# A change to a kernel

A Trainium2 kernel in Tile for eight cores. Each change is traced through the code before it is run; then its result is given, and at the end why.

## The inputs

From the reference program:

~~~python
kernel_name = 'mk_prb_d2_jaxref_r8_2739e7'
~~~

The reference program's inputs, by name, type and shape, before any split over the cores:

~~~text
L0_attn_hidden_states: bfloat16 [4, 512, 256]
L0_attn_w_qkv: bfloat16 [768, 256]
L0_attn_b_qkv: bfloat16 [768]
L0_attn_w_out: bfloat16 [256, 256]
L0_attn_b_out: bfloat16 [256]
L0_ffn_gate_weight: bfloat16 [16, 256]
L0_ffn_w_gate: bfloat16 [16, 256, 176]
L0_ffn_w_up: bfloat16 [16, 256, 176]
L0_ffn_w_down: bfloat16 [16, 176, 256]
L0_ffn_ws_gate: bfloat16 [256, 352]
L0_ffn_ws_up: bfloat16 [256, 352]
L0_ffn_ws_down: bfloat16 [352, 256]
L1_attn_w_qkv: bfloat16 [384, 256]
L1_attn_b_qkv: bfloat16 [384]
L1_attn_w_out: bfloat16 [256, 256]
L1_attn_b_out: bfloat16 [256]
L1_ffn_W1: bfloat16 [7, 256, 256]
L1_ffn_Wg: bfloat16 [7, 256, 256]
L1_ffn_W2: bfloat16 [7, 256, 256]
L1_ffn_Ws1: bfloat16 [256, 256]
L1_ffn_Wsg: bfloat16 [256, 256]
L1_ffn_Ws2: bfloat16 [256, 256]
L1_ffn_gate_w: bfloat16 [256, 7]
L1_ffn_gate_b: bfloat16 [7]
L1_ffn_biases: bfloat16 [7]
~~~

## The kernel

This version passes the check below. Parts that the changes do not touch are left out, as marked.

~~~python
from contextlib import ExitStack
import concourse.bass as bass
from concourse import mybir
from concourse.libnrt import (
    PhysicalAddress,
    get_dma_mask_from_physical,
    logical_to_physical_core_id,
)
# ... lines 9 to 14 stand in the diff
AX = mybir.AxisListType
# ... lines 16 to 22 stand in the diff
    phys = logical_to_physical_core_id(arm.logical - arm.logical % 8 + rank)
    pa = PhysicalAddress.from_phys(phys)
    return pa, get_dma_mask_from_physical(arm.pa.phys, phys)
def kernel(tc, ins, outs):
    with ExitStack() as es:
        _build(tc, ins, outs, es)
def _build(tc, ins, outs, es):
    nc = tc.nc
    cst = es.enter_context(tc.sbuf_pool(name="cst", bufs=1))
    wk = es.enter_context(tc.sbuf_pool(name="wk", bufs=2))
    ps = es.enter_context(tc.psum_pool(name="ps", bufs=1))
    es.enter_context(tc.manual_schedule(engines={ET.PE, ET.DVE, ET.Activation}))
    def st(shape, dt, name):
        return cst.tile(shape, dt, name=name, tag=name)
    def psum_t(shape, dt=F32):
        return ps.tile(shape, dt, name="pt", tag="t", bufs=1)
    def psum_m(shape, dt=F32):
        return ps.tile(shape, dt, name="pm", tag="m", bufs=1)
    def psum_b(shape, dt=F32):
        return ps.tile(shape, dt, name="pb", tag="accb", bufs=1)
    def psum_s(shape, dt=F32):
        return ps.tile(shape, dt, name="pss", tag="s", bufs=2)
    mm = nc.tensor.matmul
    peer = st([128, 2, 2, 128], F16, "peer")
    gat = st([128, 7, 2, 256], BF16, "gat")
    cc = es.enter_context(tc.collective(replica_groups=GROUPS, shared_outs=[peer[:], gat[:]], sems=3))
    recv0, recv1, rv = cc.sems
    dr = es.enter_context(tc.tile_pool(name="dr", bufs=1, space=bass.MemoryType.DRAM))
    V, S, G, T = nc.vector, nc.scalar, nc.gpsimd, nc.tensor
# ... lines 52 to 54 left out
    for i, off in ((0, half * 256), (1, 256 - half * 256)):
        nc.sync.dma_start(
            out=xa[:, 2 * i : 2 * i + 2, :],
            in_=x_in[0, bass.ds(off, 256), :].rearrange("(t p) h -> p t h", p=128),
        )
    wq0 = st([128, 6, 256], BF16, "wq0")
    S.dma_start(out=wq0[:], in_=ins["L0_attn_w_qkv"].rearrange("(c p) h -> p c h", p=128))
    b0row = st([128, 128], BF16, "b0row")
    V.memset(b0row[:], 0.0)
    S.dma_start(out=b0row[0:6, :], in_=ins["L0_attn_b_qkv"].rearrange("(c p) -> c p", p=128))
# ... lines 65 to 67 left out
    nc.sync.dma_start(out=wsg[:], in_=ins["L0_ffn_ws_gate"].rearrange("(k p) f -> p k f", p=128))
    nc.sync.dma_start(out=wsu[:], in_=ins["L0_ffn_ws_up"].rearrange("(k p) f -> p k f", p=128))
    gw0 = st([16, 256], BF16, "gw0")
    nc.sync.dma_start(out=gw0[:], in_=ins["L0_ffn_gate_weight"][:, :])
    wo0 = st([128, 2, 256], BF16, "wo0")
# ... lines 73 to 80 stand in the diff
    cb = (0, 4, 11, 16, 22)
    for i in range(4):
        e0, e1 = eb[i : i + 2]
        for dst, name in ((wg, "L0_ffn_w_gate"), (wu, "L0_ffn_w_up")):
            for k in range(2):
                nc.sync.dma_start(
                    out=dst[:, k, e0:e1, :],
# ... lines 88 to 99 left out
    w1o = st([128, 2, 256], BF16, "w1o")
    nc.sync.dma_start(out=w1o[:], in_=ins["L1_attn_w_out"].rearrange("(c p) h -> p c h", p=128))
# ... lines 102 to 122 left out
    for dst, name in ((W1, "L1_ffn_Ws1"), (Wg, "L1_ffn_Wsg"), (W2, "L1_ffn_Ws2")):
        nc.sync.dma_start(out=dst[:, 7, :, :], in_=ins[name].rearrange("(k p) f -> p k f", p=128))
    for dst, name in ((W1, "L1_ffn_W1"), (Wg, "L1_ffn_Wg"), (W2, "L1_ffn_W2")):
        nc.sync.dma_start(out=dst[:, 0:7, :, :], in_=ins[name].rearrange("e (k p) f -> p e k f", p=128))
    nc.sync.dma_start(out=bo1[:], in_=ins["L1_attn_b_out"][:].partition_broadcast(128))
    id32 = st([128, 128], F32, "id32")
    id16 = st([128, 128], F16, "id16")
    idb = st([128, 128], BF16, "idb")
    idm = st([128, 128], BF16, "idm")
    for t, v in ((id16, 1.0), (idb, 1.0), (id32, 1.0), (idm, 1.0 / 64)):
        G.memset(t[:], 0.0)
# ... lines 134 to 141 stand in the diff
    Wz1 = st([128, 2, 128], BF16, "Wz1")
    V.memset(Wz1[:], 0.0)
    sel = st([128, 2816], F16, "sel")
    for lo, hi in ((0, 768), (768, 1792), (1792, 2816)):
        v = sel[:, lo:hi]
        G.memset(v, 1.0)
        G.affine_select(
            out=v, in_=v, compare_op=ALU.is_ge, fill=0.0, base=lo, pattern=[[1, hi - lo]], channel_multiplier=-176
        )
        G.affine_select(
            out=v, in_=v, compare_op=ALU.is_ge, fill=0.0, base=175 - lo, pattern=[[-1, hi - lo]],
# ... lines 153 to 157 left out
    bd = st([128, 4, 32], BF16, "bd")
    bdsel = st([128, 4, 32], BF16, "bdsel")
    G.memset(bdsel[:], 0.0)
    for r in range(4):
        G.memset(bdsel[32 * r : 32 * r + 1, r, :], 1.0)
    offc = st([128, 1], F32, "offc")
    mpad = [st([128, 4, 128], BF16, f"mpad{i}") for i in range(2)]
    for t in mpad:
        G.memset(t[:], 0.0)
    wqp = st([128, 2, 8, 128], BF16, "wqp")
# ... lines 168 to 179 stand in the diff
    xn32 = st([128, 2, 256], F32, "xn32")
    xnT = st([128, 2, 512], F16, "xnT")
    xnT32 = st([128, 2, 256], F32, "xnT32")
    A = st([128, 2, 256], F16, "A")
    woT = st([128, 2, 256], BF16, "woT")
    M0 = st([128, 2, 256], F16, "M0")
# ... lines 186 to 189 left out
    tmpT = st([128, 2, 256], F16, "tmpT")
    xr = st([128, 2, 256], F32, "xr")
    stt = [st([128, 2, 6], F32, f"stt{i}") for i in range(2)]
    mv = [st([128, 2, 2], F32, f"mv{i}") for i in range(2)]
    rs = [st([128, 2], F32, f"rs{i}") for i in range(2)]
    nmr = st([128, 2], F32, "nmr")
    pa = psum_m([128, 2, 256])
    for h1 in range(2):
        for o in range(2):
            mm(pa[:, h1, :], wq0[:, o, 128 * h1 : 128 * h1 + 128], wq0[:, 2 + o, :], start=o == 0, stop=o == 1)
    pb0 = psum_b([128, 6])
    mm(pb0[:], b0row[:], idb[:, 0:6], start=True, stop=True)
    bn(xa, 0, stt[0], 0)
# ... lines 203 to 213 stand in the diff
    V.tensor_copy(b0c[:], pb0[:])
    for t in range(2):
        S.activation(xn32[:, t, :], xa[:, t, :], ACTF.Identity, bias=nmr[:, t : t + 1], scale=rs[0][:, t : t + 1])
# ... lines 217 to 223 stand in the diff
        for t in range(2):
            for k in range(2):
                T.transpose(pt[:, k, t, :], xn[:, 2 * hv + t, 128 * k : 128 * k + 128], id16[:])
        V.tensor_copy(xnT[:, :, 256 * hv : 256 * hv + 256], pt[:].rearrange("p k t c -> p k (t c)"))
    def transpose2(dst, src, psum, cp):
        pt = psum([128, 2, 2, 128], BF16)
        for oc in range(2):
            for k in range(2):
                T.transpose(pt[:, k, oc, :], src[:, oc, 128 * k : 128 * k + 128], idb[:])
        cp(dst[:], pt[:].rearrange("p k o c -> p k (o c)"))
    x_transposes(0)
    pkb = psum_b([128, 2])
    for h2 in range(2):
        for o in range(2):
            mm(pkb[:, h2 : h2 + 1], wq0[:, 2 + o, 128 * h2 : 128 * h2 + 128], b0c[:, o : o + 1], start=o == 0, stop=o == 1)
    V.tensor_scalar(kb[:], pkb[:], 1.0 / 16, None, ALU.mult)
    ptm = psum_m([128, 2, 256])
# ... lines 241 to 247 stand in the diff
        V.tensor_scalar(tmpT[:, h2, :], ptm[:, h2, :], 1.0 / 16, kb[:, h2 : h2 + 1], ALU.mult, ALU.add)
    x_transposes(1)
    def gate_w():
        pt = psum_t([128, 2, 128])
        for qt in range(2):
            mm(pt[:, qt, :], Wz[:, qt, :], id16[:], start=True, stop=True)
        V.tensor_copy(WT0[:], pt[:].rearrange("p q c -> p (q c)"))
    def m0_mm():
        pm_ = psum_t([128, 2, 256])
        for h1 in range(2):
            for o in range(2):
                mm(pm_[:, h1, :], wq0[:, 4 + o, 128 * h1 : 128 * h1 + 128], woT[:, o, :], start=o == 0, stop=o == 1)
        S.copy(M0[:], pm_[:])
    def rb_mm():
        pb = psum_t([128, 256])
        for o in range(2):
            mm(pb[:], b0c[:, 4 + o : 5 + o].to_broadcast([128, 128]), woT[:, o, :], start=o == 0, stop=o == 1)
        V.tensor_tensor(rb0[:], pb[:], bo0[:], ALU.add)
        for t in range(2):
            G.tensor_tensor(xr[:, t, :], xa[:, t, :], rb0[:], ALU.add)
    PT0 = st([128, 4, 256], F16, "PT0")
    ctxT0 = st([128, 2, 256], F16, "ctxT0")
    def pt_trans(qt):
        pt = psum_t([128, 4, 128], F16)
        for kt in range(4):
            T.transpose(pt[:, kt, :], P0[:, qt, 128 * kt : 128 * kt + 128], id16[:])
        S.copy(PT0[:, :, 128 * qt : 128 * qt + 128], pt[:])
    def ctx_mm():
        pt = psum_t([128, 2, 256])
        for h in range(2):
            for kt in range(4):
                mm(pt[:, h, :], xn[:, kt, 128 * h : 128 * h + 128], PT0[:, kt, :], start=kt == 0, stop=kt == 3)
        S.copy(ctxT0[:], pt[:])
    def up_mm(s, wgate, wup, cols, rhs, tok):
        for which, w in ((0, wgate), (1, wup)):
# ... lines 283 to 290 stand in the diff
    def acc_of(qt):
        if acc0[qt] is None:
            acc0[qt] = ps.tile([128, 256], F32, name=f"acc0{qt}", tag=("acc", "accb")[qt], bufs=1)
        return acc0[qt]
    def att_out():
        for qt in range(2):
            for h in range(2):
                mm(acc_of(qt)[:], ctxT0[:, h, 128 * qt : 128 * qt + 128], M0[:, h, :],
                   start=not st0[qt], stop=False, skip_group_check=True)
                st0[qt] = True
    def up0(i):
        s = psum_s([128, 2, 2, 256])
# ... lines 303 to 305 left out
        else:
            c = 256 * (i - 2)
            cols = [(c, 128), (c + 128, 128)]
            wa, wb_ = (lambda k, c, n: wgf[:, k, c : c + n]), (lambda k, c, n: wuf[:, k, c : c + n])
        up_mm(s, wa, wb_, cols, lambda k: xnT[:, k, 0:256], slice(0, 256))
        n, nn = cols[0][1], len(cols)
        if i < 2:
            sl = wk.tile([128, 2, 256], F32, name="sl2", tag="e1th", bufs=2)
            S.activation(sl[0:n, 0:nn, :], s[0:n, 0, 0:nn, :], ACTF.Tanh, scale=0.5)
        else:
            sl = wk.tile([128, 2, 256], F16, name="sl", tag="e0sl", bufs=3)
            S.activation(sl[0:n, 0:nn, :], s[0:n, 0, 0:nn, :], ACTF.Silu)
        pairs[i] = (s, sl, n, nn)
    def t0(i):
        s, sl, n, nn = pairs[i]
        t = wk.tile([128, 2, 256], F16, name="tt", tag="e0tt", bufs=5)
        if i < 2:
            w = wk.tile([128, 2, 256], F32, name="w2", tag="e1w", bufs=2)
            V.scalar_tensor_tensor(
                w[0:n, 0:nn, :], sl[0:n, 0:nn, :], 1.0, s[0:n, 0, 0:nn, :], ALU.add, ALU.mult
            )
            sl = w
        V.tensor_tensor(t[0:n, 0:nn, :], s[0:n, 1, 0:nn, :], sl[0:n, 0:nn, :], ALU.mult)
        pairs[i] = t
    def wb0(i):
        wb = psum_m([128, 2, 256])
        for ci in range(2):
            c = 256 * (i - 2) + 128 * ci
            mm(wb[:, ci, :], sel[:, c : c + 128], WT0[:], start=True, stop=True)
        a = wk.tile([128, 2, 256], F16, name="aa", tag="e0aa", bufs=11)
        V.tensor_tensor(a[:], wb[:], pairs[i][:], ALU.mult)
        pairs[i] = a
    def down0(i, qt, last=False):
        if i == 0:
            ch = [(wsd[:, 0, :], 128), (wsd[:, 1, :], 128)]
        elif i == 1:
# ... lines 342 to 344 left out
        for ci, (w, n) in enumerate(ch):
            mm(acc_of(qt)[:], pairs[i][0:n, ci, 128 * qt : 128 * qt + 128], w,
               start=not st0[qt], stop=last and ci == len(ch) - 1, skip_group_check=True)
            st0[qt] = True
# ... lines 349 to 355 stand in the diff
        for k in range(2):
            for oc in range(3):
                T.transpose(pt[:, k, oc, :], w1q[:, oc, 128 * k : 128 * k + 128], idb[:])
        for k in range(2):
            for a in range(2):
                S.copy(
# ... lines 362 to 364 left out
            S.copy(
                wkp[:, k, :, :].rearrange("p a (r e) -> p a r e", r=4)[:, :, :, 0:8],
                pt[:, k, 2, 0:64].rearrange("p (a r d) -> p a r d", a=2, r=4),
            )
        S.copy(wv1[:], pt[:, :, 2, 64:128])
    def prep_b():
        pt = psum_t([128, 10])
        mm(pt[:], brow[:].rearrange("p r e -> p (r e)"), idb[:, 0:10], start=True, stop=True)
        V.tensor_copy(bq1[:], pt[:, 0:8])
        V.scalar_tensor_tensor(bk1[:], col8[:].to_broadcast([128, 2]), 64.0, pt[:, 8:10], ALU.mult, ALU.add)
        V.tensor_copy(gw1f[:], gw1[:])
        V.tensor_scalar(offc[:], col8[:], -OFF * 8.0 ** 0.5 / 64, None, ALU.mult)
        G.tensor_scalar(W2[:, 7, :, :], W2[:, 7, :, :], 0.5, None, ALU.mult)
    def prep_bd():
        pt = psum_t([128, 128])
        mm(pt[:], ones8[:], bdsel[:].rearrange("p r e -> p (r e)"), start=True, stop=True)
        V.tensor_copy(bd[:].rearrange("p r e -> p (r e)"), pt[:])
# ... lines 382 to 384 left out
    pg = psum_t([128, 2, 16], BF16)
    for k in range(2):
        T.transpose(pg[:, k, :], gw0[:, 128 * k : 128 * k + 128], idb[0:16, 0:16])
    V.tensor_copy(gT0[:], pg[:])
    p32 = psum_m([128, 2, 2, 128], F32)
    for t in range(2):
        for k in range(2):
            T.transpose(p32[:, k, t, :], xn32[:, t, 128 * k : 128 * k + 128], id32[:])
    S.copy(xnT32[:], p32[:].rearrange("p k t c -> p k (t c)"))
    P0 = st([128, 2, 512], F16, "P0")
    nm0 = st([128, 2], F32, "nm0")
    sm0 = st([128, 2], F32, "sm0")
    psc = [psum_b([128, 512]), psum_t([128, 512])]
    for qt in range(2):
# ... lines 399 to 401 left out
    for qt in range(2):
        V.tensor_reduce(nm0[:, qt : qt + 1], psc[qt][:], AX.X, ALU.max, negate=True)
        S.activation(P0[:, qt, :], psc[qt][:], ACTF.Exp, bias=nm0[:, qt : qt + 1], accum_out=sm0[:, qt : qt + 1])
    plg = psum_m([128, 2, 16])
    for qt in range(2):
        for k in range(2):
            mm(plg[:, qt, :], xnT32[:, k, 128 * qt : 128 * qt + 128], gT0[:, k, :], start=k == 0, stop=k == 1)
# ... lines 409 to 414 left out
    WT0 = st([128, 256], F16, "WT0")
    V.tensor_copy(lg0[:], plg[:])
    for qt in range(2):
        V.max(mx0[:, qt, :], lg0[:, qt, :])
    V.tensor_scalar(ng0[:], mx0[:, :, 0], -1.0, None, ALU.mult)
    for qt in range(2):
        S.activation(ex0[:, qt, :], lg0[:, qt, :], ACTF.Exp, bias=ng0[:, qt : qt + 1], accum_out=sg0[:, qt : qt + 1])
    S.preload_act_table(ACTF.Silu)
    V.reciprocal(sm0[:], sm0[:])
    for qt in range(2):
        V.tensor_scalar(P0[:, qt, :], P0[:, qt, :], sm0[:, qt : qt + 1], None, ALU.mult)
    V.reciprocal(sg0[:], sg0[:])
    for qt in range(2):
        V.scalar_tensor_tensor(Wt0[:, qt, :], lg0[:, qt, :], mx0[:, qt, 3:4], ex0[:, qt, :], ALU.is_ge, ALU.mult)
        V.tensor_scalar(Wz[:, qt, 0:16], Wt0[:, qt, :], sg0[:, qt : qt + 1], None, ALU.mult)
    NP = 13
    HOLD = 6
    def prep_sd():
        G.tensor_scalar(wsd[:, 0:2, :], wsd[:, 0:2, :], 0.5, None, ALU.mult)
        G.tensor_scalar(wsd[0:96, 2, :], wsd[0:96, 2, :], 0.5, None, ALU.mult)
    prep_sd()
    extra = {
        2: [lambda: transpose2(woT, wo0, psum_b, S.copy)],
        3: [gate_w],
        4: [lambda: pt_trans(0)],
        5: [lambda: pt_trans(1)],
        6: [m0_mm],
        7: [ctx_mm],
# ... lines 443 to 449 stand in the diff
        for f in extra.get(i, []):
            f()
        if i - 1 >= 3:
            wb0(i - 1)
# ... lines 454 to 472 left out
    down0(NP - 1, 0, last=True)
    x1 = st([128, 2, 256], F32, "x1")
    y32 = st([128, 2, 256], F32, "y32")
    yT32 = st([128, 2, 2, 128], F32, "yT32")
    yT = st([128, 2, 2, 128], F16, "yT")
# ... lines 478 to 499 stand in the diff
            cc.remote_dma(dst, yT[:, t, :, :], remote_sem=sem, pid=pa_.pnc, routing_id=pa_.rid, dma_engine_mask=mask)
    def q_proj(t, a, psum, eng):
        pq = psum([128, 4, 128])
        for j in range(4):
            for k in range(2):
                mm(pq[:, j, :], wqp[:, k, 4 * a + j, :], yT[:, t, k, :], start=k == 0, stop=k == 1)
        dst = qT[:, a, :, 128 * t : 128 * t + 128]
        if eng is V:
            V.tensor_tensor(dst, pq[:], bq1[:, 4 * a : 4 * a + 4].unsqueeze(2).to_broadcast([128, 4, 128]), ALU.add)
# ... lines 509 to 556 stand in the diff
    s1 = st([128, 2], F32, "s1")
    pr1 = st([128, 2, 7], F32, "pr1")
    bp1 = st([128, 2, 8], F32, "bp1")
    mx1 = st([128, 2, 8], F32, "mx1")
    w1s = st([128, 2], F32, "w1s")
    Wt1 = st([128, 2, 7], F32, "Wt1")
    G.memset(bp1[:], -1.0e30)
    def gate1_a(psum):
        plg = psum([128, 2, 8])
        for qt in range(2):
            for k in range(2):
                mm(plg[:, qt, 0:7], yT32[:, qt, k, :], gw1f[:, k, :], start=k == 0, stop=k == 1)
        V.tensor_tensor(lg1[:], plg[:, :, 0:7], gb1[:].unsqueeze(1).to_broadcast([128, 2, 7]), ALU.add)
        V.tensor_reduce(ng1[:], lg1[:], AX.X, ALU.max, negate=True)
        for qt in range(2):
            S.activation(ex1[:, qt, :], lg1[:, qt, :], ACTF.Exp, bias=ng1[:, qt : qt + 1], accum_out=s1[:, qt : qt + 1])
    def gate1_b():
        V.reciprocal(s1[:], s1[:])
        for qt in range(2):
            V.tensor_scalar(pr1[:, qt, :], ex1[:, qt, :], s1[:, qt : qt + 1], None, ALU.mult)
        V.tensor_tensor(bp1[:, :, 0:7], pr1[:], bs1[:].unsqueeze(1).to_broadcast([128, 2, 7]), ALU.add)
        for qt in range(2):
            V.max(mx1[:, qt, :], bp1[:, qt, :])
            V.scalar_tensor_tensor(
                Wt1[:, qt, :], bp1[:, qt, 0:7], mx1[:, qt, 2:3], pr1[:, qt, :], ALU.is_ge, ALU.mult,
                accum_out=w1s[:, qt : qt + 1],
            )
        V.reciprocal(w1s[:], w1s[:])
        for qt in range(2):
# ... lines 586 to 592 stand in the diff
            tt1[e] = wk.tile([128, 2, 256], BF16, name="tt1", tag="e0aa", bufs=11)
        return tt1[e]
    ups = {}
    WT1 = st([8, 256], BF16, "WT1")
    WB1 = st([128, 7, 256], BF16, "WB1")
    def up1_mm(e, toks):
        if e not in ups:
            ups[e] = psum_s([128, 2, 2, 256])
        for t in toks:
            up_mm(
                ups[e], lambda k, c, n: W1[:, e, k, c : c + n], lambda k, c, n: Wg[:, e, k, c : c + n],
                [(0, 128), (128, 128)], (lambda k: yT[:, :, k, :]) if t is None else (lambda k: yT[:, t, k, :]),
                slice(0, 256) if t is None else slice(128 * t, 128 * t + 128),
            )
    def act1(e):
        s = ups[e]
        th = wk.tile([128, 2, 256], F32, name="th", tag="e1th", bufs=2)
        w = wk.tile([128, 2, 256], F32, name="w", tag="e1w", bufs=2)
# ... lines 611 to 626 stand in the diff
            mm(pt[:, qt, :], Wz1[:, qt, :], idb[:], start=True, stop=True)
        V.tensor_copy(WT1[:], pt[0:8, :, :].rearrange("p q c -> p (q c)"))
        wdr = dr.tile([8, 256], BF16, name="wdr")
        nc.sync.dma_start(out=wdr[:], in_=WT1[:])
        nc.sync.dma_start(
            out=WB1[:].rearrange("p e t -> p (e t)"),
            in_=wdr[0:7, :].rearrange("e t -> (e t)").partition_broadcast(128),
        )
    a1s = {}
    def mul1(e):
        if e < 7:
            G.tensor_tensor(tt1[e][:], tt1[e][:], WB1[:, e, :].unsqueeze(1).to_broadcast([128, 2, 256]), ALU.mult)
        a1s[e] = tt1[e][:]
    def down1(e, last=False):
        if accs[0] is None:
            accs[0] = ps.tile([128, 2, 256], F32, name="acc1", tag="acc", bufs=1)
        for ci in range(2):
            for qt in range(2):
                mm(accs[0][:, qt, :], a1s[e][:, ci, 128 * qt : 128 * qt + 128], W2[:, e, ci, :],
# ... lines 646 to 795 stand in the diff
        if r == 0:
            cc.wait_entry_barrier(synchronizes=[gat[:]])
            nc.sync.dma_start(out=ov[:, 0, :, :], in_=xo[:])
            n = 0
            for o in range(1, 8):
                src = logical_to_physical_core_id(arm.logical + o)
                n += bin(get_dma_mask_from_physical(src, arm.pa.phys)).count("1")
            cc.wait_inc(rv, n, acquire=[gat[:]])
            nc.sync.dma_start(out=ov[:, 1:8, :, :], in_=gat[:])
        else:
            pa_, mask = _route(arm, 0)
            cc.remote_dma(gat[:, r - 1, :, :], xo[:], remote_sem=rv, pid=pa_.pnc, routing_id=pa_.rid, dma_engine_mask=mask)
~~~

## The check

Each version is built for the chip and then run in the instruction-level simulator with its race detector on. The run must end, and the outputs must be finite and agree with the reference within bounds. A version can fail by a data race, a semaphore race, a deadlock, NaN or inf, wrong values, a read of memory that it has not written, or a refusal by the build. The simulator fills memory that was never written with NaN and refuses most reads of bytes that still belong to an earlier tile. Tile gives a tile its slot at its first write; tiles of one tag take their slots in the order in which the code first writes them, while other ready work may be reordered; a deadlock over slots is found when the kernel is built. The race detector takes semaphore waits and drains, with what follows from them, as order. Queue order serves between TensorE's matmuls and transposes, except in the row-tile case below; on another engine it does not order a compute instruction's write after an earlier compute instruction's read, whatever the distance. It also counts as data races, when nothing orders them, two engines on one PSUM bank and 32-partition quadrant, reads included; two matmuls from different row tiles of one tiling mode into one bank and quadrant; and two Pool instructions in which different Q7 cores both read or both write the same 16 partitions, the cores being counted from each operand's start partition. A wait on an engine's compute instruction covers its earlier compute instructions. Most reads of SBUF or PSUM bytes last written under another tensor's name are refused, padding included.

## Change 1, to the kernel above

~~~diff
--- before.py
+++ after.py
@@ -9,6 +9,7 @@
 F32 = mybir.dt.float32
 BF16 = mybir.dt.bfloat16
 U8 = mybir.dt.uint8
+I32 = mybir.dt.int32
 F16 = mybir.dt.float16
 ALU = mybir.AluOpType
 ACTF = mybir.ActivationFunctionType
@@ -16,7 +17,8 @@
 ET = mybir.EngineType
 GROUPS = [list(range(8))]
 EPS = 1e-5
-OFF = 64.0
+OFF = 72.0
+DEN_MAX = 1.0e34
 def input_shard_spec():
     return {"L0_attn_hidden_states": (("core_a", "core_b"), None, None)}
 def _route(arm, rank):
@@ -73,8 +75,10 @@
     nc.sync.dma_start(out=wo0[:], in_=ins["L0_attn_w_out"].rearrange("(c p) h -> p c h", p=128))
     bo0 = st([128, 256], BF16, "bo0")
     nc.sync.dma_start(out=bo0[:], in_=ins["L0_attn_b_out"][:].partition_broadcast(128))
-    wg = st([128, 2, 16, 176], BF16, "wg")
-    wu = st([128, 2, 16, 176], BF16, "wu")
+    wg, wu = (
+        wk.tile([128, 8192], BF16, name=n, tag="PT", bufs=2)[:, 0:5632].rearrange("p (k e f) -> p k e f", k=2, e=16)
+        for n in ("wg", "wu")
+    )
     wd = st([128, 22, 256], BF16, "wd")
     wd_v = ins["L0_ffn_w_down"].rearrange("e f h -> (e f) h").rearrange("(c p) h -> p c h", p=128)
     eb = (0, 3, 8, 12, 16)
@@ -134,8 +138,9 @@
         G.affine_select(
             out=t[:], in_=t[:], compare_op=ALU.not_equal, fill=v, base=0, pattern=[[-1, 128]], channel_multiplier=1
         )
-    epst = st([128, 1], F32, "epst")
-    V.memset(epst[:], EPS)
+    nhalf = st([128, 2], F32, "nhalf")
+    V.memset(nhalf[:], -0.5)
+    ve = [st([128, 2], F32, f"ve{i}") for i in range(2)]
     col8 = st([128, 1], F32, "col8")
     Wz = st([128, 2, 128], F16, "Wz")
     V.memset(Wz[:], 0.0)
@@ -168,12 +173,17 @@
     G.memset(wqp[:], 0.0)
     wkp = st([128, 2, 2, 128], BF16, "wkp")
     G.memset(wkp[:], 0.0)
-    vp = st([128, 4, 8, 9], BF16, "vp")
-    G.memset(vp[:], 1.0)
+    vp = st([128, 4, 8, 32], BF16, "vp")
+    G.memset(vp[:], 0.0)
+    ones32 = st([128, 32], BF16, "ones32")
+    V.memset(ones32[:], 1.0)
+    w1oP = st([128, 2, 2, 4, 128], BF16, "w1oP")
+    G.memset(w1oP[:], 0.0)
     def bn(src, t, stt, i):
         V.bn_stats(stt[:, i, :], src[:, t, :])
-    def rstd(rs, mv):
-        S.activation(rs[:], mv[:, :, 1], ACTF.Sqrt, bias=epst[:])
+    def rstd(i, c=slice(0, 2)):
+        V.tensor_scalar(ve[i][:, c], mv[i][:, c, 1], EPS, None, ALU.add)
+        G.tensor_tensor(rs[i][:, c], ve[i][:, c], nhalf[:, c], ALU.pow)
     def norm_to(dst, src, mv, rs, t, i):
         V.tensor_scalar(dst[:, t, :], src[:, t, :], mv[:, i, 0:1], rs[:, i : i + 1], ALU.subtract, ALU.mult)
     xn = st([128, 4, 256], F16, "xn")
@@ -203,11 +213,10 @@
     bn(xa, 1, stt[0], 1)
     V.bn_aggr(mv[0][:, 0, :], stt[0][:, 0, :])
     V.bn_aggr(mv[0][:, 1, :], stt[0][:, 1, :])
-    rstd(rs[0], mv[0])
+    rstd(0)
     V.tensor_reduce(col8[:], id32[:, 8::32], AX.X, ALU.add)
     bn(xa, 2, stt[1], 0)
     S.copy(A[:], pa[:])
-    V.reciprocal(rs[0][:], rs[0][:])
     norm_to(xn, xa, mv[0], rs[0], 0, 0)
     norm_to(xn, xa, mv[0], rs[0], 1, 1)
     V.scalar_tensor_tensor(nmr[:], mv[0][:, :, 0], -1.0, rs[0][:], ALU.mult, ALU.mult)
@@ -217,7 +226,7 @@
     bn(xa, 3, stt[1], 1)
     V.bn_aggr(mv[1][:, 0, :], stt[1][:, 0, :])
     V.bn_aggr(mv[1][:, 1, :], stt[1][:, 1, :])
-    rstd(rs[1], mv[1])
+    rstd(1)
     S.preload_act_table(ACTF.Exp)
     def x_transposes(hv):
         pt = psum_t([128, 2, 2, 128], F16)
@@ -241,7 +250,6 @@
     for h2 in range(2):
         for h1 in range(2):
             mm(ptm[:, h2, :], A[:, h1, 128 * h2 : 128 * h2 + 128], xnT[:, h1, 0:256], start=h1 == 0, stop=h1 == 1)
-    V.reciprocal(rs[1][:], rs[1][:])
     norm_to(xn, xa, mv[1], rs[1], 2, 0)
     norm_to(xn, xa, mv[1], rs[1], 3, 1)
     for h2 in range(2):
@@ -283,8 +291,8 @@
             for ci, (c, n) in enumerate(cols):
                 for k in range(2):
                     mm(s[0:n, which, ci, tok], w(k, c, n), rhs(k), start=k == 0, stop=k == 1)
-    wgf = wg[:].rearrange("p k e f -> p k (e f)")
-    wuf = wu[:].rearrange("p k e f -> p k (e f)")
+    wgf = wg.rearrange("p k e f -> p k (e f)")
+    wuf = wu.rearrange("p k e f -> p k (e f)")
     acc0 = [None, None]
     st0 = [False, False]
     pairs = {}
@@ -349,7 +357,20 @@
     wv1 = st([128, 2, 64], BF16, "wv1")
     bq1 = st([128, 8], F32, "bq1")
     bk1 = st([128, 2], F32, "bk1")
-    w1oT = st([128, 2, 256], BF16, "w1oT")
+    woP = st([128, 2, 4, 256], BF16, "woP")
+    def prep_wo():
+        for a in range(2):
+            for oc in range(2):
+                G.tensor_copy(
+                    w1oP[:, oc, a, :, :].rearrange("p j (r e) -> p j r e", r=4)[:, :, :, 0:8],
+                    w1o[:, oc, 128 * a : 128 * a + 128].rearrange("p (r j d) -> p j r d", r=4, j=4),
+                )
+    def prep_wo_t(a):
+        pt = psum_t([128, 4, 2, 128], BF16)
+        for j in range(4):
+            for oc in range(2):
+                T.transpose(pt[:, j, oc, :], w1oP[:, oc, a, j, :], idb[:])
+        S.copy(woP[:, a, :, :], pt[:].rearrange("p j o c -> p j (o c)"))
     gw1f = st([128, 2, 7], F32, "gw1f")
     def prep_q():
         pt = psum_t([128, 2, 3, 128], BF16)
@@ -443,7 +464,8 @@
         8: [rb_mm, att_out],
         9: [prep_q],
         10: [prep_b],
-        11: [prep_bd, lambda: transpose2(w1oT, w1o, psum_t, S.copy)],
+        11: [prep_bd, prep_wo, lambda: prep_wo_t(0)],
+        12: [lambda: prep_wo_t(1)],
     }
     for i in range(2, NP):
         up0(i)
@@ -478,22 +500,25 @@
     qT = st([128, 2, 4, 256], F16, "qT")
     kT = st([128, 2, 512], F16, "kT")
     SC = 8.0 ** -0.5
-    def x1_add(t):
+    post = {}
+    turn = [0]
+    def nb(shape, dt=F32):
+        turn[0] ^= 1
+        return (psum_m, psum_b)[turn[0]](shape, dt)
+    def x1_stats(t):
         V.tensor_tensor(x1[:, t, :], acc0[t][:], xr[:, t, :], ALU.add)
-    def x1_stats(t):
         bn(x1, t, stt[0], t)
         V.bn_aggr(mv[0][:, t, :], stt[0][:, t, :])
-        S.activation(rs[1][:, t : t + 1], mv[0][:, t, 1:2], ACTF.Sqrt, bias=epst[:])
+        rstd(0, slice(t, t + 1))
     def y_norm(t):
-        V.reciprocal(rs[1][:, t : t + 1], rs[1][:, t : t + 1])
-        V.tensor_scalar(y32[:, t, :], x1[:, t, :], mv[0][:, t, 0:1], rs[1][:, t : t + 1], ALU.subtract, ALU.mult)
+        V.tensor_scalar(y32[:, t, :], x1[:, t, :], mv[0][:, t, 0:1], rs[0][:, t : t + 1], ALU.subtract, ALU.mult)
         G.tensor_tensor(x1[:, t, :], x1[:, t, :], bo1[:], ALU.add)
-    def y_trans(t):
+    def y_trans(t, cp):
         pt = psum_m([128, 2, 128], F32)
         for k in range(2):
             T.transpose(pt[:, k, :], y32[:, t, 128 * k : 128 * k + 128], id32[:])
-        V.tensor_copy(yT[:, t, :, :], pt[:])
-        return pt
+        cp(yT[:, t, :, :], pt[:])
+        S.copy(yT32[:, t, :, :], pt[:])
     def send(t, dst, sem):
         for arm in tc.SwitchCoreId([ET.Pool], n=128):
             pa_, mask = _route(arm, (arm.logical % 8) ^ 1)
@@ -509,48 +534,46 @@
         else:
             for j in range(4):
                 S.activation(dst[:, j, :], pq[:, j, :], ACTF.Identity, bias=bq1[:, 4 * a + j : 4 * a + j + 1])
-    def k_mm(src, psum):
-        p = psum([128, 2, 2, 128])
+    sq = st([128, 2, 512], BF16, "sq")
+    nw = st([128, 2, 128], F32, "nw")
+    mk = st([128, 2, 128], U8, "mk")
+    ks = st([128, 2, 128], F16, "ks")
+    bdm = bd[:].rearrange("p r e -> p (r e)")
+    def blk(b):
+        return slice(128 * b, 128 * b + 128)
+    def k_mm(src, t, b, psum, eng):
+        p = psum([128, 2, 128])
         for a in range(2):
             for k in range(2):
-                mm(p[:, a, :, :], wkp[:, k, a, :], src[:, :, k, :], start=k == 0, stop=k == 1)
-        return p
-    def v_mm(src, psum):
+                mm(p[:, a, :], wkp[:, k, a, :], src[:, t, k, :], start=k == 0, stop=k == 1)
+        for a in range(2):
+            S.activation(sq[:, a, blk(b)], p[:, a, :], ACTF.Square, bias=bk1[:, a : a + 1])
+        if eng is V:
+            V.tensor_tensor(kT[:, :, blk(b)], p[:], bk1[:].unsqueeze(2).to_broadcast([128, 2, 128]), ALU.add)
+        else:
+            for a in range(2):
+                S.activation(kT[:, a, blk(b)], p[:, a, :], ACTF.Identity, bias=bk1[:, a : a + 1])
+    def challenge(b, psum):
+        pn = psum([128, 2, 128])
+        for a in range(2):
+            mm(pn[:, a, :], bdm, sq[:, a, blk(b)], start=True, stop=True)
+        if b == 0:
+            S.copy(nw[:], pn[:])
+            S.copy(ks[:], kT[:, :, blk(0)])
+            return
+        V.tensor_tensor(mk[:], pn[:], nw[:], ALU.is_ge)
+        V.copy_predicated(ks[:], mk[:], kT[:, :, blk(b)])
+        if b < 3:
+            V.tensor_tensor(nw[:], pn[:], nw[:], ALU.max)
+    def v_proj(src, hv, psum):
         p = psum([128, 2, 64])
         for t in range(2):
             for k in range(2):
                 mm(p[:, t, :], src[:, t, k, :], wv1[:, k, :], start=k == 0, stop=k == 1)
-        return p
-    def k_ev(p, hv):
-        v = kT[:, :, 256 * hv : 256 * hv + 256]
-        for a in range(2):
-            S.activation(
-                sq[:, a, 256 * hv : 256 * hv + 256], p[:, a, :, :].rearrange("p t c -> p (t c)"), ACTF.Square,
-                bias=bk1[:, a : a + 1],
-            )
-        V.tensor_tensor(
-            v, p[:].rearrange("p a t c -> p a (t c)"), bk1[:].unsqueeze(2).to_broadcast([128, 2, 256]), ALU.add
-        )
-    def v_ev(p, hv):
         V.tensor_tensor(
             vp[:, 2 * hv : 2 * hv + 2, :, 0:8], p[:].rearrange("p t (g d) -> p t g d", g=8),
             bv1[:].rearrange("p (g d) -> p g d", g=8).unsqueeze(1).to_broadcast([128, 2, 8, 8]), ALU.add,
         )
-    sq = st([128, 2, 512], BF16, "sq")
-    nw = st([128, 2, 2, 128], F32, "nw")
-    mk = st([128, 2, 128], U8, "mk")
-    ks = st([128, 2, 128], F16, "ks")
-    bdm = bd[:].rearrange("p r e -> p (r e)")
-    def challenge(pn, b, blk, last):
-        V.tensor_tensor(mk[:], pn[:, :, 128 * b : 128 * b + 128], nw[:, :, 0, :], ALU.is_ge)
-        V.copy_predicated(ks[:], mk[:], kT[:, :, 128 * blk : 128 * blk + 128])
-        if not last:
-            V.tensor_tensor(nw[:, :, 0, :], pn[:, :, 128 * b : 128 * b + 128], nw[:, :, 0, :], ALU.max)
-    def norms(hv, psum):
-        pn = psum([128, 2, 256])
-        for a in range(2):
-            mm(pn[:, a, :], bdm, sq[:, a, 256 * hv : 256 * hv + 256], start=True, stop=True)
-        return pn
     lg1 = st([128, 2, 7], F32, "lg1")
     ex1 = st([128, 2, 7], F32, "ex1")
     ng1 = st([128, 2], F32, "ng1")
@@ -586,7 +609,6 @@
             V.tensor_scalar(Wz1[:, qt, 0:7], Wt1[:, qt, :], w1s[:, qt : qt + 1], 0.5, ALU.mult, ALU.mult)
     started = [False]
     accs = [None]
-    ctx1 = st([128, 2, 256], F16, "ctx1")
     tt1 = {}
     def tt_of(e):
         if e not in tt1:
@@ -611,16 +633,20 @@
         S.activation(th[:], s[:, 0, :, :], ACTF.Tanh, scale=0.5)
         V.scalar_tensor_tensor(w[:], th[:], 1.0, s[:, 0, :, :], ALU.add, ALU.mult)
         V.tensor_tensor(tt_of(e)[:], s[:, 1, :, :], w[:], ALU.mult)
-    def half1(e, ci):
-        s = psum_m([128, 2, 256])
+    def half1(n, e, ci):
+        s = nb([128, 2, 256])
         for which, wt in ((0, W1), (1, Wg)):
             for k in range(2):
                 mm(s[:, which, :], wt[:, e, k, 128 * ci : 128 * ci + 128], yT[:, :, k, :], start=k == 0, stop=k == 1)
-        th = wk.tile([128, 256], F32, name="thh", tag="e1thh", bufs=2)
-        w = wk.tile([128, 256], F32, name="wh", tag="e1wh", bufs=2)
-        S.activation(th[:], s[:, 0, :], ACTF.Tanh, scale=0.5)
-        V.scalar_tensor_tensor(w[:], th[:], 1.0, s[:, 0, :], ALU.add, ALU.mult)
-        V.tensor_tensor(tt_of(e)[:, ci, :], s[:, 1, :], w[:], ALU.mult)
+        def rest():
+            th = wk.tile([128, 256], F32, name="thh", tag="e1thh", bufs=2)
+            w = wk.tile([128, 256], F32, name="wh", tag="e1wh", bufs=2)
+            S.activation(th[:], s[:, 0, :], ACTF.Tanh, scale=0.5)
+            V.scalar_tensor_tensor(w[:], th[:], 1.0, s[:, 0, :], ALU.add, ALU.mult)
+            V.tensor_tensor(tt_of(e)[:, ci, :], s[:, 1, :], w[:], ALU.mult)
+            if ci == 1:
+                mul1(e)
+        post.setdefault(n + 1, []).append(rest)
     def wb1(psum):
         pt = psum([128, 2, 128])
         for qt in range(2):
@@ -646,150 +672,210 @@
                    start=not started[0], stop=last and ci == 1 and qt == 1, skip_group_check=True)
                 started[0] = True
     units = [(0, 0), (0, 1), (1, 0), (1, 1)]
-    def max_part(u, r, psum):
+    PTs = {}
+    sps = {}
+    avs = {}
+    ctxP = st([128, 2, 2, 4, 128], F16, "ctxP")
+    rmin = st([128, 256], F32, "rmin")
+    rm = st([128, 4], F32, "rm")
+    xo = st([128, 2, 256], BF16, "xo")
+    V.memset(rm[:], 1.0)
+    G.memset(rmin[:], 1.0)
+    def max_part(u, r):
         qt, a = units[u]
-        p = psum([128, 4, 128])
+        p = nb([128, 4, 128])
         for j in range(4):
             mm(p[:, j, :], qT[32 * r : 32 * r + 9, a, j, 128 * qt : 128 * qt + 128],
                ks[32 * r : 32 * r + 9, a, :], start=True, stop=True)
         V.tensor_reduce(mpad[u % 2][:, :, 32 * r + 8], p[:], AX.X, ALU.max, negate=True)
-    def max_add(u, psum, halves=(None,)):
+    def shift_add(u, pr, off):
         qt, a = units[u]
-        pt = psum([128, 4, 128])
+        pt = nb([128, 4, 128])
         for j in range(4):
             mm(pt[:, j, :], mpad[u % 2][:, j, :], idm[:], start=True, stop=True)
-        for h in halves:
-            pr = slice(0, 128) if h is None else slice(64 * h, 64 * h + 64)
-            qv = qT[pr, a, :, 128 * qt : 128 * qt + 128]
+        qv = qT[pr, a, :, 128 * qt : 128 * qt + 128]
+        if off:
             V.scalar_tensor_tensor(qv, pt[pr], offc[pr, 0:1], qv, ALU.add, ALU.add)
-    PTs = {}
-    def st_mm(s, kt):
-        u, rp = divmod(s, 2)
+        else:
+            V.tensor_tensor(qv, pt[pr], qv, ALU.add)
+    def st_mm(n):
+        u, rp, kt = n // 8, n // 4 % 2, n % 4
         qt, a = units[u]
-        if kt == 0:
-            PTs[s] = wk.tile([128, 4, 2, 4, 128], BF16, name="PT", tag="PT", bufs=2)
+        if n % 8 == 0:
+            PTs[u] = wk.tile([128, 8192], BF16, name="PT", tag="PT", bufs=2)[:].rearrange(
+                "p (kt rp ri j q) -> p kt rp ri j q", kt=4, rp=2, ri=2, j=4
+            )
         p = psum_s([128, 2, 512])
         for ri in range(2):
             r = 2 * rp + ri
-            mm(p[:, ri, :], kT[32 * r : 32 * r + 9, a, 128 * kt : 128 * kt + 128],
+            mm(p[:, ri, :], kT[32 * r : 32 * r + 9, a, blk(kt)],
                qT[32 * r : 32 * r + 9, a, :, 128 * qt : 128 * qt + 128], start=True, stop=True)
-        S.activation(PTs[s][:, kt, :, :, :], p[:].rearrange("p r (j q) -> p r j q", j=4), ACTF.Exp, scale=SC)
-    rcs = st([128, 8, 2, 4], F32, "rcs")
-    def av_mm(s):
-        u, rp = divmod(s, 2)
+        sps[n] = p
+    def exp(n):
+        u, rp, kt = n // 8, n // 4 % 2, n % 4
+        S.activation(PTs[u][:, kt, rp], sps[n][:].rearrange("p r (j q) -> p r j q", j=4), ACTF.Exp, scale=SC)
+    def av(u, jp, kt, rs_, psum):
         qt, a = units[u]
-        pt = psum_t([128, 2, 4, 9])
-        for ri in range(2):
-            for j in range(4):
-                for kt in range(4):
-                    mm(pt[:, ri, j, :], PTs[s][:, kt, ri, j, :], vp[:, kt, 4 * a + 2 * rp + ri, :],
-                       start=kt == 0, stop=kt == 3)
-        rc = rcs[:, s, :, :]
-        V.reciprocal(rc, pt[:, :, :, 8])
-        g0 = 4 * a + 2 * rp
-        dst = ctx1[:, qt, 32 * g0 : 32 * g0 + 64].rearrange("p (r j d) -> p r j d", r=2, j=4)
-        V.tensor_tensor(dst, pt[:, :, :, 0:8], rc.unsqueeze(3).to_broadcast([128, 2, 4, 8]), ALU.mult)
-    xo = st([128, 2, 256], BF16, "xo")
-    ctxT = st([128, 2, 2, 128], F16, "ctxT")
+        if (u, jp) not in avs:
+            avs[u, jp] = psum([128, 2, 256])
+        p = avs[u, jp]
+        for w in range(2):
+            for r in rs_:
+                mm(p[32 * r : 32 * r + 32, w, :], ones32[:] if w else vp[:, kt, 4 * a + r, :],
+                   PTs[u][:, kt, r // 2, r % 2, 2 * jp : 2 * jp + 2, :],
+                   start=w == 0 and kt == 0, stop=w == 1 and kt == 3, skip_group_check=True)
+    def av_fin(u, jp, low=None):
+        qt, a = units[u]
+        p = avs.pop((u, jp))
+        rec = wk.tile([128, 256], F32, name="rec", tag="rec", bufs=2)
+        V.reciprocal(rec[:], p[:, 1, :])
+        V.tensor_tensor(
+            ctxP[:, qt, a, 2 * jp : 2 * jp + 2, :], p[:, 0, :].rearrange("p (j q) -> p j q", j=2),
+            rec[:].rearrange("p (j q) -> p j q", j=2), ALU.mult,
+        )
+        if low == "pool":
+            G.tensor_tensor(rmin[:], rmin[:], rec[:], ALU.min)
+        elif low is not None:
+            V.tensor_reduce(rm[:, low : low + 1], rec[:], AX.X, ALU.min)
     def moe_add():
         for qt in range(2):
             V.tensor_tensor(x1[:, qt, :], accs[0][:, qt, :], x1[:, qt, :], ALU.add)
-    def out_proj(qt):
-        pt = psum_t([128, 2, 128], F16)
-        for k in range(2):
-            T.transpose(pt[:, k, :], ctx1[:, qt, 128 * k : 128 * k + 128], id16[:])
-        V.tensor_copy(ctxT[:, qt, :, :], pt[:])
-        po = psum_b([128, 256])
-        for k in range(2):
-            mm(po[:], ctxT[:, qt, k, :], w1oT[:, k, :], start=k == 0, stop=k == 1)
-        V.tensor_tensor(xo[:, qt, :], po[:], x1[:, qt, :], ALU.add)
-    x1_add(0)
+    po = {}
+    def out_mm(qt, a):
+        if qt not in po:
+            po[qt] = psum_m([128, 256])
+        for j in range(4):
+            mm(po[qt][:], ctxP[:, qt, a, j, :], woP[:, a, j, :], start=a == 0 and j == 0, stop=a == 1 and j == 3,
+               skip_group_check=True)
+    def out_add(qt):
+        V.tensor_tensor(xo[:, qt, :], po.pop(qt)[:], x1[:, qt, :], ALU.add)
     x1_stats(0)
     for i in range(HOLD + 2, NP):
         down0(i, 1, last=i == NP - 1)
     y_norm(0)
-    x1_add(1)
+    S.preload_act_table(ACTF.Exp)
+    y_trans(0, S.copy)
+    send(0, peer[:, 0, :, :], recv0)
     x1_stats(1)
-    S.preload_act_table(ACTF.Exp)
-    py = y_trans(0)
-    S.copy(yT32[:, 0, :, :], py[:])
-    send(0, peer[:, 0, :, :], recv0)
+    k_mm(yT, 0, 0, psum_b, S)
     q_proj(0, 0, psum_t, S)
-    up1_mm(7, [0])
     y_norm(1)
-    py = y_trans(1)
-    S.copy(yT32[:, 1, :, :], py[:])
+    y_trans(1, V.tensor_copy)
     send(1, peer[:, 1, :, :], recv1)
     cc.wait_inc(recv0, 16, acquire=[peer[:, 0, :, :]])
     cc.wait_inc(recv1, 16, acquire=[peer[:, 1, :, :]])
-    pk = k_mm(yT, psum_b)
-    k_ev(pk, 0)
-    up1_mm(7, [1])
-    pv = v_mm(yT, psum_m)
-    v_ev(pv, 0)
+    challenge(0, psum_b)
+    k_mm(yT, 1, 1, psum_t, V)
+    up1_mm(7, [None])
+    challenge(1, psum_b)
+    v_proj(yT, 0, psum_m)
     act1(7)
-    pn = norms(0, psum_t)
-    S.copy(nw[:], pn[:].rearrange("p a (b c) -> p a b c", b=2))
-    S.copy(ks[:], kT[:, :, 0:128])
-    V.tensor_tensor(mk[:], nw[:, :, 1, :], nw[:, :, 0, :], ALU.is_ge)
-    V.copy_predicated(ks[:], mk[:], kT[:, :, 128:256])
-    V.tensor_tensor(nw[:, :, 0, :], nw[:, :, 0, :], nw[:, :, 1, :], ALU.max)
     up1_mm(0, [None])
+    q_proj(0, 1, psum_t, S)
+    k_mm(peer, 0, 2, psum_b, V)
     act1(0)
-    q_proj(0, 1, psum_m, S)
-    pk = k_mm(peer, psum_b)
-    k_ev(pk, 1)
-    pv = v_mm(peer, psum_t)
-    v_ev(pv, 1)
-    pn = norms(1, psum_m)
-    challenge(pn, 0, 2, False)
-    challenge(pn, 1, 3, True)
-    q_proj(1, 0, psum_t, S)
-    for r in range(2):
-        max_part(0, r, (psum_b, psum_m)[r])
-    max_add(0, psum_t, [0])
-    for r in range(2, 4):
-        max_part(0, r, (psum_b, psum_m)[r % 2])
-    gate1_a(psum_b)
-    q_proj(1, 1, psum_m, S)
+    challenge(2, psum_m)
+    k_mm(peer, 1, 3, psum_t, V)
+    challenge(3, psum_m)
+    v_proj(peer, 1, psum_b)
+    max_part(0, 0)
+    max_part(0, 1)
+    shift_add(0, slice(0, 64), True)
     mul1(7)
+    allp = slice(0, 128)
     fill = {
-        (0, 0): [lambda: max_add(0, psum_t, [1]), lambda: max_part(1, 0, psum_b)],
-        (0, 1): [lambda: max_part(1, 1, psum_b), lambda: half1(1, 0)],
-        (0, 2): [lambda: max_part(1, 2, psum_b), lambda: down1(7)],
-        (0, 3): [lambda: max_part(1, 3, psum_b), lambda: half1(1, 1)],
-        (1, 1): [lambda: max_add(1, psum_b), gate1_b],
-        (1, 2): [lambda: half1(2, 0)],
-        (1, 3): [lambda: wb1(psum_b), lambda: half1(2, 1)],
-        (2, 0): [lambda: max_part(2, 0, psum_b), lambda: mul1(0), lambda: mul1(1), lambda: mul1(2)],
-        (2, 1): [lambda: half1(3, 0)],
-        (2, 2): [lambda: max_part(2, 1, psum_b)],
-        (2, 3): [lambda: half1(3, 1), lambda: max_part(2, 2, psum_b)],
-        (3, 0): [lambda: max_part(2, 3, psum_b), lambda: mul1(3)],
-        (3, 1): [lambda: half1(4, 0), lambda: down1(0)],
-        (3, 2): [lambda: max_add(2, psum_b)],
-        (3, 3): [lambda: half1(4, 1), lambda: down1(1)],
-        (4, 0): [lambda: max_part(3, 0, psum_b), lambda: mul1(4)],
-        (4, 1): [lambda: half1(5, 0), lambda: down1(2)],
-        (4, 2): [lambda: max_part(3, 1, psum_b)],
-        (4, 3): [lambda: half1(5, 1), lambda: max_part(3, 2, psum_b), lambda: down1(3)],
-        (5, 0): [lambda: max_part(3, 3, psum_b), lambda: mul1(5)],
-        (5, 1): [lambda: half1(6, 0)],
-        (5, 2): [lambda: max_add(3, psum_b), lambda: down1(4)],
-        (5, 3): [lambda: half1(6, 1), lambda: mul1(6)],
-        (6, 1): [lambda: down1(5)],
-        (6, 3): [lambda: down1(6, last=True), moe_add],
-        (7, 1): [lambda: out_proj(0)],
+        0: [lambda n: max_part(0, 2), lambda n: max_part(0, 3)],
+        1: [lambda n: shift_add(0, slice(64, 128), True), lambda n: gate1_a(nb)],
+        2: [lambda n: max_part(1, 0), lambda n: gate1_b()],
+        3: [lambda n: max_part(1, 1), lambda n: wb1(nb), lambda n: mul1(0)],
+        4: [lambda n: max_part(1, 2), lambda n: down1(7)],
+        5: [lambda n: max_part(1, 3), lambda n: q_proj(1, 0, nb, V)],
+        6: [lambda n: shift_add(1, allp, True)],
+        7: [lambda n: q_proj(1, 1, nb, V), lambda n: half1(n, 1, 0)],
+        8: [lambda n: half1(n, 1, 1)],
+        9: [lambda n: max_part(2, 0)],
+        10: [lambda n: half1(n, 2, 0)],
+        11: [lambda n: max_part(2, 1)],
+        12: [lambda n: half1(n, 2, 1), lambda n: max_part(2, 2)],
+        13: [lambda n: max_part(2, 3), lambda n: down1(0)],
+        14: [lambda n: shift_add(2, allp, True), lambda n: half1(n, 3, 0)],
+        15: [lambda n: half1(n, 3, 1)],
+        16: [lambda n: down1(1)],
+        17: [lambda n: max_part(3, 0), lambda n: half1(n, 4, 0)],
+        18: [lambda n: max_part(3, 1)],
+        19: [lambda n: half1(n, 4, 1), lambda n: down1(2)],
+        20: [lambda n: max_part(3, 2)],
+        21: [lambda n: half1(n, 5, 0), lambda n: max_part(3, 3)],
+        22: [lambda n: shift_add(3, allp, True), lambda n: down1(3)],
+        23: [lambda n: half1(n, 5, 1)],
+        24: [lambda n: half1(n, 6, 0)],
+        25: [lambda n: half1(n, 6, 1)],
+        26: [lambda n: down1(4)],
+        27: [lambda n: out_mm(0, 0), lambda n: out_mm(0, 1)],
+        28: [lambda n: down1(5)],
+        30: [lambda n: down1(6, last=True), lambda n: moe_add(), lambda n: out_add(0), lambda n: out_mm(1, 0)],
     }
-    for s in range(8):
-        for kt in range(4):
-            st_mm(s, kt)
-            if kt == 1 and s >= 1:
-                av_mm(s - 1)
-            for f in fill.get((s, kt), []):
-                f()
-    av_mm(7)
-    out_proj(1)
+    st_mm(0)
+    for n in range(32):
+        exp(n)
+        if n < 31:
+            st_mm(n + 1)
+        for f in post.get(n, []):
+            f()
+        for f in fill.get(n, []):
+            f(n)
+        pieces = []
+        if 8 <= n < 24:
+            pieces = [(n // 8 - 1, n % 8 // 4, n % 4)]
+        elif 24 <= n < 28:
+            pieces = [(2, (n - 24) // 2, 2 * (n % 2) + i) for i in range(2)]
+        for u, jp, kt in pieces:
+            av(u, jp, kt, range(4), psum_t)
+            if kt == 3:
+                av_fin(u, jp, "pool")
+        for rp, kts in {28: [(0, (0, 1))], 29: [(0, (2, 3))], 30: [(1, (0, 1))], 31: [(1, (2, 3))]}.get(n, []):
+            for kt in kts:
+                for jp in range(2):
+                    av(3, jp, kt, (2 * rp, 2 * rp + 1), (psum_t, psum_b)[jp])
+        if n == 30:
+            V.tensor_reduce(rm[:, 2:3], rmin[:], AX.X, ALU.min)
+    av_fin(3, 0, 0)
+    av_fin(3, 1, 1)
+    out_mm(1, 1)
+    f01 = st([128, 4], BF16, "f01")
+    fi = st([1, 1], I32, "fi")
+    V.tensor_scalar(f01[:], rm[:], 1.0 / DEN_MAX, None, ALU.is_lt)
+    pf = psum_t([1, 4])
+    mm(pf[:], ones32[:, 0:1], f01[:], start=True, stop=True)
+    with nc.allow_low_precision("counts of at most 512"):
+        V.tensor_reduce(fi[:], pf[:], AX.X, ALU.add)
+    out_add(1)
+    bad = nc.values_load(
+        fi[:], engines=(ET.PE, ET.DVE, ET.Activation, ET.Pool, ET.SP), min_val=0, max_val=512
+    )
+    with tc.If(bad > 0, preferred_fallthrough_block=False):
+        for u in range(4):
+            qt, a = units[u]
+            for r in range(4):
+                for jp in range(2):
+                    p = psum_s([128, 2, 512])
+                    for ji in range(2):
+                        j = 2 * jp + ji
+                        mm(p[:, ji, :], qT[32 * r : 32 * r + 9, a, j, 128 * qt : 128 * qt + 128],
+                           kT[32 * r : 32 * r + 9, a, :], start=True, stop=True)
+                    V.tensor_reduce(mpad[u % 2][:, 2 * jp : 2 * jp + 2, 32 * r + 8], p[:], AX.X, ALU.max, negate=True)
+            shift_add(u, allp, False)
+            for n in range(8 * u, 8 * u + 8):
+                st_mm(n)
+                exp(n)
+            for jp in range(2):
+                for kt in range(4):
+                    av(u, jp, kt, range(4), psum_t)
+                av_fin(u, jp)
+            if u % 2:
+                out_mm(qt, 0)
+                out_mm(qt, 1)
+                out_add(qt)
     ov = outs[0].rearrange("b s h -> (b s) h").rearrange("(r t p) h -> p r t h", t=2, p=128)
     for arm in tc.SwitchCoreId([ET.Pool, ET.SP], n=128):
         r = arm.logical % 8
~~~

### Trace

1. The hunks, in the diff's order.
- `I32` is added, `OFF` goes from 64 to 72, and `DEN_MAX` is new.
- `wg`, `wu` become views of 8192-element bf16 tiles in `wk`, tag "PT", bufs=2.
- `epst` gives way to `nhalf` and `ve`. `vp` widens to 32 columns. `ones32` and `w1oP` are new. `rstd` becomes an add on DVE and a pow on Pool, and the matching reciprocals go.
- `w1oT` gives way to `w1oP` -> `woP` through `prep_wo` and `prep_wo_t` (tag "t"), at extra 11 and 12.
- `nb` alternates tags "m" and "accb". `x1_stats`, `y_norm`, `y_trans`, `k_mm`, `challenge` and `v_proj` are reshaped.
- `half1` defers its second part through `post`.
- Attention: `av` writes transposed contexts per 32-partition quadrant, `ctxP` replaces `ctx1`/`ctxT`, and `out_mm` contracts `ctxP` with `woP`.
- The 32-trip loop is new, followed by a denominator test, `values_load` and a `tc.If` fallback.

2. "PT" slots. Do the weights and the four units fit two slots? `wg` and `wu` take both at their DMAs. `PTs[0]` is first written by `exp(0)`, after all `up0` matmuls. `PTs[2]` is first written at n=16; unit 0 is read at n=8..15. `PTs[3]` is written from n=24; unit 1 is read at n=16..23. Each release precedes the next first write in code order. Each `exp` writes 2*4*128=1024 elements, and eight of them fill all 8192, so no leftover weight bytes are read. Closed.

3. SBUF growth: the PT/weight change saves 38912-32768=6144 bytes. `vp`, `w1oP`, `woP`, `ctxP`, `rec`, `rmin` and the small ones add about 12.5 KB net of the removals. Growth is about 6.4 KB; the whole total cannot be formed from the printed lines.

4. PSUM: tags t, m, accb and acc take one bank each, and s takes 2 slots of 2 banks: 8 banks. `w1oP` transposes fill 4*2*128*2=2048 bytes, one bank.

5. `av` accumulation. `p` is [128,2,256] fp32, one bank. For each r, `start=w == 0 and kt == 0` comes first in quadrant r. The w=1 matmul then finds clear bits and overwrites, and later kt trips add. The Trainium skill's PSUM page gives the zero region as bank x quadrants written, so starting r=2,3 at n=30 leaves r=0,1 alone. All have K=128, so there is one row tile and only the column tile differs. Closed.

6. Row tiles: `max_part` uses a single r per bank. In `st_mm` the two r values go to `p[:, 0, :]` and `p[:, 1, :]`, separate banks. The fallback keeps one r per tile. No collision.

7. Does the deferred `rest` lock up `nb`? At n=7, `half1(n, 1, 0)` allocates; its rest runs at n=8 before that trip's fills. At n=12 `half1` is followed by one `max_part`, which takes the other bank. At n=21 the same holds. The last is `half1(25, 6, 1)`, rest at 26. `po[0]` takes m at 27; `avs[3,1]` takes accb at 28. `out_add(0)` at n=30 precedes `out_mm(1, 0)`. No release comes later in code than its waiter.

8. `down1` readiness: `mul1(1)` runs at post 9, `down1(1)` at 16; `mul1(6)` at post 26, `down1(6)` at 30. `wb1` at n=3 precedes `mul1(0)`. Closed.

9. Norms: `ve[i]` is written by DVE, then `rs` by Pool from `ve` and `nhalf`, all SBUF. This gives (var+eps)^-0.5 directly, so dropping the reciprocals is consistent. `x1_stats(t)` and `y_norm(t)` both use `rs[0]`. Closed, given that Pool takes `pow`, on which the Trainium skill does not say.

10. Output weights. Which channel order does the old code use? `dst = ctx1[:, qt, 32 * g0 : 32 * g0 + 64]` viewed as `"p (r j d)"` with `g0 = 4 * a + 2 * rp`: channel = 128a + 32r + 8j + d. Old `w1oT` transposed `w1o` straight, so column 128a+32r+8j+d of `w1o` belongs to head (a,r,j).

11. The new context: `p[32 * r : 32 * r + 32, ...]` comes from `vp[:, kt, 4 * a + r, :]` and `PTs[..., 2 * jp : 2 * jp + 2, :]`. So `ctxP[32r+d, qt, a, j, q]` holds head (a,r,j), dim d. `out_mm` pairs it with `woP[32r+d, a, j, :]`, which `prep_wo_t` transposes from `w1oP[:, oc, a, j, 32r+d]`. That element must hold `w1o` column 128a+32r+8j+d.

12. What does `prep_wo` put there? The output view is `"p j (r e) -> p j r e"` cut to `0:8`, shape [128,4,4,8] with axes (j, r, d). The input view is `"p (r j d) -> p r j d"`, shape [128,4,4,8] with axes (r, j, d). The sizes match, so the build accepts the copy, but axes 1 and 2 are paired by position. At (j=x, r=y) the copy stores column 128a+32x+8y+d, where 32y+8x is needed. Trips: (0,0) gets 0, right; (j=0, r=1) gets column 8, needs 32; (j=3, r=1) gets 104, needs 56; (3,3) gets 120, right. Only the diagonal agrees, 4 of 16 heads per a.

13. Does another place swap r and j to compensate? `q_proj` fills `qT[:, a, j]` from `wqp[:, k, 4a+j]`; the left-out wqp scatter is not in the diff and served the old order of step 10 with the same (r, j) indices. `kT` and `vp` use r as the KV group in both. `ctxP` and `woP` are indexed [a, j] alike. Nothing compensates: 12 of 16 heads per a are multiplied by another head's output weights.

14. Unwritten data? `w1oP` is memset by Pool before the copies, so unused columns are zero. `vp` columns 8..31 are zero, so `ctxP` there is 0. The denominators from `ones32` fill all rows, so `rec` is finite. Result: finite numbers.

15. The tail: `rm` column 3 keeps 1.0, column 2 comes at n=30 after unit 2's last `av_fin` at n=27, and 0 and 1 after the loop. `pf` is [1,4] with K=128. The count is at most 512, matching `max_val=512`. If the branch were taken, it would use the same `woP`, so it repairs nothing.

16. Weighing: slots, banks, accumulation bits and tests close on the printed lines. The head swap in `prep_wo` is certain on every schedule, raises no build error or race, and gives finite values in every output row through `out_add`. Only a tolerance wider than the attention contribution could hide it. The forecast is wrong values.

Verdict before the run: it gives wrong values (chance of passing: 5 in 100).

### Result

The version was refused by the build.

~~~text
AssertionError: tensor_tensor on nc.gpsimd: min with in0 dt.float32, in1 dt.float32 and out dt.float32 has no Pool-engine datapath: with a floating-point out the Pool engine runs only pow, or add, subtract and mult on floating-point inputs (neuron-cc: NCC_IBIR766 "the Pool engine only supports pow/add/subtract/mult for float TensorTensor", or NCC_IXCG966 / NCC_IXCG083 when in0 is a 32- or 64-bit integer); use nc.vector.tensor_tensor
~~~

## Trying a fix

The message says the Pool engine has no datapath for a `tensor_tensor` `min` with float32 inputs and output; with a floating-point output it runs only pow, add, subtract and mult. The call is the change's `G.tensor_tensor(rmin[:], rmin[:], rec[:], ALU.min)` in `av_fin`, first reached at n=11, when unit 0 ends jp=0 with kt=3. The pow in `rstd` is permitted. A repair can keep the running minimum on an engine that has `min`: VectorE, which the message names, already writes `rec` and later reduces `rmin`. The pairing of step 12 is left alone: its `w1o` line as printed was not found in the version to be patched, so that finding is unconfirmed.

~~~diff
--- before.py
+++ after.py
@@ -735,5 +735,5 @@
         )
         if low == "pool":
-            G.tensor_tensor(rmin[:], rmin[:], rec[:], ALU.min)
+            V.tensor_tensor(rmin[:], rmin[:], rec[:], ALU.min)
         elif low is not None:
             V.tensor_reduce(rm[:, low : low + 1], rec[:], AX.X, ALU.min)
~~~

VectorE takes the float32 `min`, and buffers, slots and space stay as they were. The refusal stopped the build inside the loop, so `values_load`, the `tc.If` fallback and the SBUF total are untested. The larger risk is step 12: if `prep_wo` does pair (j, r) with (r, j), the values are wrong. The missing match speaks against that line as printed but does not prove the right order. The two readings weigh about evenly. Chance of passing: 55 in 100.

The patched version passed the check.

The run confirms that the check accepts `min` on VectorE; the patched version was not run on a chip. The patch cures the fault for the check and gives up only Pool's place for the running minimum. No output shows whether the `tc.If` branch ran. The `w1o` line that step 12 quotes was not found because step 12 misquotes it: the diff prints `"p (r j d) -> p j r d"`, not the order `p r j d`. So the "larger risk" in the forecast was none.

## Why change 1 failed

The deciding rule is the message's own: for a floating-point output, Pool's `tensor_tensor` takes a short list of operations, and a minimum is not on it. Before the change nothing could break it here: the kernel kept no `rmin` and tested no denominators, and the Pool `tensor_tensor` calls in its printed lines are additions and products. The builder stops at the assertion, before any value is computed.

On a chip. The build refuses this version, so no program exists and nothing reaches a chip.

The trace in hindsight. No step checked the operation of the Pool call on `rmin`. Step 15 follows `rm` column 2 past it and considers only timing. Step 9 met the same question for `pow` and went no further; the message allows pow. Listing each new Pool `tensor_tensor` with its operation and dtypes would have shown `min` as an operation still to be confirmed before the run.

Steps 12, 13 and 16 forecast wrong values from `prep_wo`, which is false. Step 12 quotes the input view as ordered (r, j, d), but the diff has `.rearrange("p (r j d) -> p j r d", r=4, j=4)`. Both views are ordered (j, r, d), so at (j=x, r=y) the copy takes column 32y+8x, as needed. All heads get their own output weights, and no swap needs compensating. The patched version keeps the line and passed. Step 3's figures recount: 6144 bytes saved against about 12.5 KB added.

To carry over. When a change puts a `tensor_tensor` with a floating-point output on Pool, whether new or moved there, check the ALU operation itself against what Pool's float `tensor_tensor` accepts, besides memory and dtype: `min` is refused, while pow, and add, subtract and mult on floating-point inputs, are allowed. Before a layout mismatch found on paper is called certain, compare the quoted axis order letter by letter with the line in the diff.
